# A change to a kernel

A Trainium2 kernel in Tile for eight cores. Each change is traced through the code before it is run; then its result is given, and at the end why.

## The inputs

From the reference program:

~~~python
kernel_name = 'mk_conv_seq_d2_conv_nchw512_r4_beae93'
~~~

The reference program's inputs, by name, type and shape, before any split over the cores:

~~~text
x: bfloat16 [16, 128, 32, 32]
L0_conv_norm_w: bfloat16 [128]
L0_conv_norm_b: bfloat16 [128]
L0_conv_qkv_w: bfloat16 [384, 128]
L0_conv_qkv_b: bfloat16 [384]
L0_conv_proj_w: bfloat16 [128, 128]
L0_conv_proj_b: bfloat16 [128]
L1_conv_norm1_w: bfloat16 [1, 128, 1, 1]
L1_conv_conv_w: bfloat16 [128, 128]
L1_conv_conv_b: bfloat16 [128]
L1_conv_norm2_w: bfloat16 [1, 128, 1, 1]
L1_conv_ffn_w1: bfloat16 [512, 128]
L1_conv_ffn_b1: bfloat16 [512]
L1_conv_ffn_w2: bfloat16 [128, 512]
L1_conv_ffn_b2: bfloat16 [128]
~~~

## The kernel

This version passes the check below.

~~~python
import concourse.bass as bass
import concourse.tile as tile
from concourse import mybir
from concourse.libnrt import (
    PhysicalAddress,
    get_dma_mask_from_physical,
    logical_to_physical_core_id,
)
F32 = mybir.dt.float32
BF16 = mybir.dt.bfloat16
I32 = mybir.dt.int32
ACTF = mybir.ActivationFunctionType
ALU = mybir.AluOpType
ET = mybir.EngineType
C = 128
L = 1024
NIMG = 2
BLOCKS = [(0, 0, 512), (0, 512, 512), (1, 0, 512), (1, 512, 256), (1, 768, 256)]
NB = len(BLOCKS)
LAG = 2
UG = 3
TAIL = [0, 4, 3, 4, 3, 4, 2, 3, 1, 4, 2, 3, 3, 2, 4, 0, 3, 2, 4, 2, 4, 1, 4, 3, 2, 4, 4, 3, 4]
WARM = (0, 6, 8)
SAFE = 82944.0
def input_shard_spec():
    return {"x": (("core_a", "core_b", "hbm"), None, None, None)}
def kernel(tc, ins, outs):
    nc = tc.nc
    ins = {k: v[tuple(slice(None) for _ in v.shape)] for k, v in ins.items()}
    out = outs[0][:, :, :, :]
    out_v = out.rearrange("(r i) c h w -> i c r (h w)", i=NIMG)
    x_v = ins["x"].rearrange("i c h w -> i c (h w)")
    from contextlib import ExitStack
    with ExitStack() as es:
        cst = es.enter_context(tc.tile_pool(name="cst", bufs=1))
        stg = es.enter_context(tc.tile_pool(name="stg", bufs=1))
        ppool = es.enter_context(tc.tile_pool(name="pp", bufs=6))
        wk = es.enter_context(tc.tile_pool(name="wk", bufs=2))
        wl = es.enter_context(tc.tile_pool(name="wl", bufs=1))
        fb = es.enter_context(tc.tile_pool(name="fb", bufs=2))
        ps_s = es.enter_context(
            tc.tile_pool(name="ps_s", bufs=2, space=bass.MemoryType.PSUM)
        )
        ps_m = es.enter_context(
            tc.tile_pool(name="ps_m", bufs=2, space=bass.MemoryType.PSUM)
        )
        def misc(shape=(C, 512), dt=F32):
            return ps_m.tile(list(shape), dt, name="misc", tag="m")
        def stile():
            return ps_s.tile([C, UG * 512], F32, name="sps", tag="s")
        recv = [stg.tile([C, 8, w], BF16, name=f"recv{b}") for b, (_, _, w) in enumerate(BLOCKS)]
        ysb = [stg.tile([C, w], BF16, name=f"ysb{b}") for b, (_, _, w) in enumerate(BLOCKS)]
        cc = es.enter_context(
            tc.collective(
                replica_groups=[list(range(8))],
                shared_outs=[r[:] for r in recv],
                sems=NB,
            )
        )
        ms = tc.manual_schedule(engines={ET.PE, ET.Activation, ET.DVE, ET.Pool})
        es.enter_context(ms)
        xs = [cst.tile([C, L], BF16, name=f"x{i}") for i in range(NIMG)]
        nc.sync.dma_start(out=xs[0][:, 0:512], in_=x_v[0, :, 0:512])
        nc.scalar.dma_start(out=xs[0][:, 512:1024], in_=x_v[0, :, 512:1024])
        qw_nat = cst.tile([C, 3, C], BF16, name="qw_nat")
        nc.sync.dma_start(
            out=qw_nat[:], in_=ins["L0_conv_qkv_w"].rearrange("(t p) c -> p t c", p=C)
        )
        NV = 11
        vecs = cst.tile([NV, C], BF16, name="vecs")
        vec_srcs = [
            ins["L0_conv_norm_w"],
            ins["L0_conv_norm_b"],
            ins["L0_conv_proj_b"],
            ins["L1_conv_conv_b"],
            ins["L1_conv_ffn_b2"],
            ins["L1_conv_norm1_w"].rearrange("a c h w -> (a c h w)"),
            ins["L1_conv_norm2_w"].rearrange("a c h w -> (a c h w)"),
        ]
        qb_row = cst.tile([1, 3 * C], BF16, name="qb_row")
        nc.scalar.dma_start(out=vecs[0:1, :], in_=vec_srcs[0][None, :])
        nc.sync.dma_start(out=vecs[1:2, :], in_=vec_srcs[1][None, :])
        nc.scalar.dma_start(out=qb_row[:], in_=ins["L0_conv_qkv_b"][None, :])
        nc.scalar.preload_act_table_set("exp_and_others")
        nc.sync.dma_start(out=xs[1][:], in_=x_v[1])
        for i in range(2, 7):
            nc.sync.dma_start(out=vecs[i : i + 1, :], in_=vec_srcs[i][None, :])
        nc.sync.dma_start(
            out=vecs[7:11, :], in_=ins["L1_conv_ffn_b1"].rearrange("(t c) -> t c", c=C)
        )
        pw_nat = cst.tile([C, C], BF16, name="pw_nat")
        nc.sync.dma_start(out=pw_nat[:], in_=ins["L0_conv_proj_w"])
        cw_nat = cst.tile([C, C], BF16, name="cw_nat")
        nc.sync.dma_start(out=cw_nat[:], in_=ins["L1_conv_conv_w"])
        w1_nat = cst.tile([C, 4, C], BF16, name="w1_nat")
        nc.sync.dma_start(
            out=w1_nat[:], in_=ins["L1_conv_ffn_w1"].rearrange("(t p) c -> p t c", p=C)
        )
        w2_nat = cst.tile([C, 4 * C], BF16, name="w2_nat")
        nc.sync.dma_start(out=w2_nat[:], in_=ins["L1_conv_ffn_w2"])
        ident = cst.tile([C, C], BF16, name="ident")
        identf = cst.tile([C, C], F32, name="identf")
        nc.gpsimd.memset(identf[:], 0.0)
        nc.gpsimd.affine_select(
            out=identf[:], in_=identf[:], compare_op=ALU.not_equal, fill=1.0, base=0,
            pattern=[[-1, C]], channel_multiplier=1,
        )
        neg_half = cst.tile([C, 8], F32, name="neg_half")
        nc.gpsimd.memset(neg_half[:], -0.5)
        vT = [[cst.tile([C, 4, 8, 32], BF16, name=f"vT{i}{h}") for h in range(2)] for i in range(NIMG)]
        pw_pad = cst.tile([C, 8, 32], BF16, name="pw_pad")
        mneg = cst.tile([C, 4, 4, 32], BF16, name="mneg")
        for h in range(2):
            nc.gpsimd.memset(vT[0][h][:, :, :, 16:32], 1.0)
        nc.gpsimd.memset(mneg[:], 0.0)
        nc.gpsimd.memset(pw_pad[:], 0.0)
        ones_b = cst.tile([C, C], BF16, name="ones_b")
        nc.vector.memset(ones_b[:], 1.0)
        junk = cst.tile([C, 512], BF16, name="junk")
        nc.vector.memset(junk[:], 0.0)
        mean_col = cst.tile([C, 1], BF16, name="mean_col")
        nc.vector.memset(mean_col[:], 1.0 / C)
        wqT = cst.tile([C, 8, 32], BF16, name="wqT")
        wkT = cst.tile([C, 8, 32], BF16, name="wkT")
        wvT = cst.tile([C, 8, 16], BF16, name="wvT")
        nc.vector.memset(wqT[:], 0.0)
        nc.vector.memset(wkT[:], 0.0)
        brow = cst.tile([1, 3, 8, 32], BF16, name="brow")
        nc.vector.memset(brow[:], 0.0)
        nc.vector.memset(brow[:, 1, :, 16:17], 1.0)
        nc.vector.tensor_copy(ident[:], identf[:])
        gsum = cst.tile([C, 32], F32, name="gsum")
        nc.vector.tensor_reduce(
            out=gsum[:], in_=identf[:].rearrange("p (g k) -> p g k", k=4),
            axis=mybir.AxisListType.X, op=ALU.add,
        )
        gmat = cst.tile([C, 32, 4], F32, name="gmat")
        nc.vector.tensor_scalar(
            out=gmat[:], in0=gsum[:, :, None].to_broadcast([C, 32, 4]),
            scalar1=0.25, scalar2=None, op0=ALU.mult,
        )
        hid = [[cst.tile([C, 512], BF16, name=f"hid{i}{h}") for h in range(2)] for i in range(NIMG)]
        qT = [
            [[cst.tile([C, 512], BF16, name=f"q{i}{g}{h}") for h in range(2)] for g in range(2)]
            for i in range(NIMG)
        ]
        kT = [
            [[cst.tile([C, 512], BF16, name=f"k{i}{g}{h}") for h in range(2)] for g in range(2)]
            for i in range(NIMG)
        ]
        vcol = cst.tile([C, NV], F32, name="vcol")
        bcol = cst.tile([C, 6], F32, name="bcol")
        bvb = cst.tile([C, 2], BF16, name="bvb")
        pbias = cst.tile([C, 1], F32, name="pbias")
        pwT = cst.tile([C, 2, C], BF16, name="pwT")
        cwT = cst.tile([C, C], BF16, name="cwT")
        w1T = cst.tile([C, 4 * C], BF16, name="w1T")
        w2T = cst.tile([C, 4, C], BF16, name="w2T")
        dsel = cst.tile([C, 4], BF16, name="dsel")
        hsel = cst.tile([C, 4], BF16, name="hsel")
        hselh = cst.tile([C, 4], F32, name="hselh")
        NW, NBB, PB, CB, B2, N1W, N2W, B1 = range(8)
        gnt = {}
        def gn_stats(i, h):
            if h == 0:
                gnt[i] = cst.tile([C, 2, 6], F32, name=f"bnst{i}")
            nc.vector.bn_stats(
                out=gnt[i][:, h, :], in_=xs[i][:, 512 * h : 512 * h + 512]
            )
        def gn_mm(i):
            st = gnt[i]
            mv = wk.tile([C, 2], F32, name="mv", tag="mv")
            nc.vector.bn_aggr(out=mv[:], in_=st[:].rearrange("p a b -> p (a b)"))
            st2 = wk.tile([C, 2], F32, name="st2", tag="st2")
            nc.vector.tensor_copy(st2[:, 0:1], mv[:, 0:1])
            nc.vector.scalar_tensor_tensor(
                out=st2[:, 1:2], in0=mv[:, 0:1], scalar=mv[:, 0:1], in1=mv[:, 1:2],
                op0=ALU.mult, op1=ALU.add,
            )
            gnt[i] = st2
        def gn_mm2(i):
            st2 = gnt[i]
            gps = misc((C, 2))
            nc.tensor.matmul(
                gps[:], lhsT=gmat[:].rearrange("p g k -> p (g k)"), rhs=st2[:],
                start=True, stop=True,
            )
            gm = wk.tile([C, 4], F32, name="gm", tag="gm")
            nc.vector.tensor_copy(gm[:, 0:2], gps[:])
            nc.vector.scalar_tensor_tensor(
                out=gm[:, 2:3], in0=gm[:, 0:1], scalar=gm[:, 0:1], in1=gm[:, 1:2],
                op0=ALU.mult, op1=ALU.subtract,
            )
            nc.vector.tensor_scalar(
                out=gm[:, 2:3], in0=gm[:, 2:3], scalar1=-1.0, scalar2=1e-5,
                op0=ALU.mult, op1=ALU.add,
            )
            rs = wk.tile([C, 3], F32, name="rs", tag="rs")
            nc.gpsimd.tensor_tensor(
                out=rs[:, 0:1], in0=gm[:, 2:3], in1=neg_half[:, 0:1], op=ALU.pow
            )
            gnt[i] = (gm, rs)
        def gn_scale(i):
            gm, rs = gnt[i]
            nc.vector.tensor_tensor(
                out=rs[:, 1:2], in0=rs[:, 0:1], in1=vcol[:, NW : NW + 1], op=ALU.mult
            )
            nc.vector.scalar_tensor_tensor(
                out=rs[:, 2:3], in0=gm[:, 0:1], scalar=rs[:, 1:2],
                in1=vcol[:, NBB : NBB + 1], op0=ALU.mult, op1=ALU.subtract,
            )
            for h in range(2):
                nc.vector.tensor_scalar(
                    out=hid[i][h][:],
                    in0=xs[i][:, 512 * h : 512 * h + 512],
                    scalar1=rs[:, 1:2], scalar2=rs[:, 2:3],
                    op0=ALU.mult, op1=ALU.subtract,
                )
        def qk_mm(dst_ps, i, s, g, h):
            w = (wqT, wkT)[s]
            nc.tensor.matmul(
                dst_ps,
                lhsT=w[:, 4 * g : 4 * g + 4, :].rearrange("c h k -> c (h k)"),
                rhs=hid[i][h][:], start=True, stop=True,
            )
        def qk_evac(src_ps, i, s, g, h, act=False):
            dst = (qT, kT)[s][i][g][h][:]
            bias = bcol[:, 2 * s + g : 2 * s + g + 1]
            if act:
                nc.scalar.activation(out=dst, in_=src_ps, func=ACTF.Identity, bias=bias)
            else:
                nc.vector.tensor_scalar(
                    out=dst, in0=src_ps, scalar1=bias, scalar2=None, op0=ALU.add,
                )
        def warm_up(sp, cols):
            nc.tensor.matmul(
                sp[:, 0:cols], lhsT=ones_b[:], rhs=junk[:, 0:cols],
                start=True, stop=True,
            )
        wt = stile()
        for r in range(22):
            warm_up(wt, 128)
        gn_stats(0, 0)
        gn_stats(0, 1)
        gn_mm(0)
        gn_mm2(0)
        for r in range(WARM[0]):
            warm_up(wt, 128)
        tp = misc((C, 3, C), BF16)
        for t in range(3):
            nc.tensor.transpose(tp[:, t, :], qw_nat[:, t, :], ident[:])
        tpv = tp[:].rearrange("c t (a) -> c (t a)").rearrange("c (h k) -> c h k", k=48)
        sa = misc((C, 256))
        vps = sa[:, 0:16].bitcast(BF16)
        nc.tensor.transpose(vps[:, 0:2], vecs[0:2, :], ident[0:2, 0:2])
        nc.vector.tensor_copy(wqT[:, :, 0:16], tpv[:, :, 0:16])
        nc.vector.tensor_copy(vcol[:, 0:2], vps[:, 0:2])
        qbv = qb_row[:].rearrange("p (h s k) -> p s h k", s=3, k=16)
        nc.vector.tensor_copy(brow[:, :, :, 0:16], qbv)
        nc.vector.tensor_copy(wkT[:, :, 0:16], tpv[:, :, 16:32])
        for s in range(3):
            for g in range(2):
                nc.tensor.matmul(
                    sa[:, 128 + 2 * s + g : 128 + 2 * s + g + 1],
                    lhsT=brow[:, s, 4 * g : 4 * g + 4, :].rearrange("p h k -> p (h k)"),
                    rhs=ones_b[0:1, 0:1],
                    start=True, stop=True,
                )
        for r in range(WARM[1]):
            warm_up(wt, 128)
        gn_scale(0)
        nc.vector.tensor_copy(bcol[:], sa[:, 128:134])
        nc.vector.tensor_copy(wvT[:], tpv[:, :, 32:48])
        sb = stile()
        sc = misc()
        qk_mm(sb[:, 0:512], 0, 0, 0, 0)
        qk_mm(sc[:], 0, 1, 0, 0)
        for r in range(WARM[2]):
            warm_up(wt, 128)
        qk_evac(sb[:, 0:512], 0, 0, 0, 0)
        qk_evac(sc[:], 0, 1, 0, 0, act=True)
        nc.vector.tensor_reduce(
            out=hselh[:], in_=identf[:].rearrange("p (j k) -> p j k", k=32),
            axis=mybir.AxisListType.X, op=ALU.add,
        )
        nc.vector.tensor_copy(hsel[:], hselh[:])
        nc.vector.tensor_copy(
            dsel[:], identf[:].rearrange("p (j k) -> p j k", k=32)[:, :, 16]
        )
        def f_qk(i, s, g, h):
            ps = misc()
            qk_mm(ps[:], i, s, g, h)
            qk_evac(ps[:], i, s, g, h)
        def f_v(i, half):
            ps = misc()
            for t in range(4):
                nc.tensor.matmul(
                    ps[:, 128 * t : 128 * t + 128],
                    lhsT=hid[i][half][:, 128 * t : 128 * t + 128],
                    rhs=wvT[:].rearrange("c h k -> c (h k)"),
                    start=True, stop=True,
                )
            nc.vector.tensor_copy(
                vT[i][half][:, :, :, 0:16],
                ps[:].rearrange("p (s h k) -> p s h k", s=4, h=8),
            )
        flag = [cst.tile([1, 1], I32, name=f"flag{i}") for i in range(NIMG)]
        nmx = [cst.tile([C, 2, 2, 2], F32, name=f"nmx{i}") for i in range(NIMG)]
        sqt = {}
        def f_square(i, s, g, h):
            src = (qT, kT)[s][i][g][h]
            t = wk.tile([C, 512], BF16, name="sq", tag=f"sq{s}{g}{h}", bufs=1)
            nc.vector.tensor_tensor(out=t[:], in0=src[:], in1=src[:], op=ALU.mult)
            sqt[(i, s, g, h)] = t
        def f_norm(i, parts):
            ps = misc((C, len(parts), 4, 4))
            for n_, (s, g, h) in enumerate(parts):
                for t in range(4):
                    nc.tensor.matmul(
                        ps[:, n_, t, :], lhsT=sqt[(i, s, g, h)][:, 128 * t : 128 * t + 128],
                        rhs=hsel[:], start=True, stop=True,
                    )
            for n_, (s, g, h) in enumerate(parts):
                nc.vector.tensor_reduce(
                    out=nmx[i][:, s, g, h : h + 1],
                    in_=ps[:, n_].rearrange("p t k -> p (t k)"),
                    axis=mybir.AxisListType.X, op=ALU.max,
                )
        def f_flag1(parts):
            mc = wk.tile([C, 2], BF16, name="mc", tag="mc")
            for s, ap in enumerate(parts):
                nc.vector.tensor_reduce(
                    out=mc[:, s : s + 1], in_=ap, axis=mybir.AxisListType.X, op=ALU.max
                )
            return mc
        def f_flag2(fl, mc):
            ps = misc((1, 2, C))
            for s in range(2):
                nc.tensor.matmul(
                    ps[:, s, :], lhsT=mc[:, s : s + 1], rhs=ident[:],
                    start=True, stop=True,
                )
            m2 = wk.tile([1, 4], F32, name="m2", tag="m2")
            nc.vector.tensor_reduce(
                out=m2[:, 0:2], in_=ps[:], axis=mybir.AxisListType.X, op=ALU.max,
            )
            nc.vector.tensor_tensor(
                out=m2[:, 2:3], in0=m2[:, 0:1], in1=m2[:, 1:2], op=ALU.mult
            )
            nc.vector.tensor_scalar(
                out=fl[:], in0=m2[:, 2:3], scalar1=SAFE, scalar2=None, op0=ALU.is_le,
            )
        def all_norms(i):
            return [nmx[i][:, s].rearrange("p g h -> p (g h)") for s in range(2)]
        def gen_pro0():
            f_v(0, 0)
            yield 0
            f_qk(0, 1, 0, 1)
            yield 1
            f_qk(0, 0, 1, 0)
            f_square(0, 0, 0, 0)
            f_square(0, 1, 0, 0)
            yield 1
            f_qk(0, 1, 1, 0)
            f_square(0, 1, 0, 1)
            f_square(0, 0, 1, 0)
            yield 1
            f_norm(0, [(0, 0, 0), (1, 0, 0), (1, 0, 1)])
            f_qk(0, 1, 1, 1)
            f_square(0, 1, 1, 0)
            yield 1
            f_norm(0, [(0, 1, 0), (1, 1, 0)])
            f_qk(0, 0, 0, 1)
            f_square(0, 1, 1, 1)
            yield 1
            f_v(0, 1)
            f_square(0, 0, 0, 1)
            yield 1
            f_norm(0, [(1, 1, 1), (0, 0, 1)])
            f_qk(0, 0, 1, 1)
            f_square(0, 0, 1, 1)
            yield 1
            f_norm(0, [(0, 1, 1)])
            mc = f_flag1(all_norms(0))
            yield 0
            f_flag2(flag[0], mc)
        def gen_w():
            vp = misc((C, 16), BF16)
            nc.tensor.transpose(vp[:, 0:NV], vecs[0:NV, :], ident[0:NV, 0:NV])
            nc.vector.tensor_copy(vcol[:, 2:NV], vp[:, 2:NV])
            nc.vector.tensor_copy(
                pw_pad[:, :, 0:16], pw_nat[:].rearrange("o (h k) -> o h k", k=16)
            )
            yield 1
            pp = misc((C, 2, C), BF16)
            for g in range(2):
                nc.tensor.transpose(
                    pp[:, g, :],
                    pw_pad[:, 4 * g : 4 * g + 4, :].rearrange("o h k -> o (h k)"),
                    ident[:],
                )
            nc.vector.tensor_copy(pwT[:], pp[:])
            nc.vector.tensor_copy(bvb[:], bcol[:, 4:6])
            yield 2
            pb = misc((C, 1))
            for g in range(2):
                nc.tensor.matmul(
                    pb[:], lhsT=pwT[:, g, :], rhs=bvb[:, g : g + 1],
                    start=(g == 0), stop=(g == 1),
                )
            nc.vector.tensor_tensor(
                out=pbias[:], in0=pb[:], in1=vcol[:, PB : PB + 1], op=ALU.add
            )
            yield 1
            cp = misc((C, C), BF16)
            nc.tensor.transpose(cp[:], cw_nat[:], ident[:])
            nc.vector.tensor_copy(cwT[:], cp[:])
            yield 1
            wp = misc((C, 4, C), BF16)
            for t in range(4):
                nc.tensor.transpose(wp[:, t, :], w1_nat[:, t, :], ident[:])
            nc.vector.tensor_scalar(
                out=w1T[:], in0=wp[:].rearrange("c t h -> c (t h)"),
                scalar1=vcol[:, N2W : N2W + 1], scalar2=None, op0=ALU.mult,
            )
            yield 1
            wp2 = misc((C, 4, C), BF16)
            for t in range(4):
                nc.tensor.transpose(wp2[:, t, :], w2_nat[:, C * t : C * t + C], ident[:])
            nc.vector.tensor_copy(w2T[:], wp2[:])
            yield 1
        def gen_img1():
            for h in range(2):
                nc.gpsimd.memset(vT[1][h][:, :, :, 16:32], 1.0)
            gn_stats(1, 0)
            gn_stats(1, 1)
            yield 1
            gn_mm(1)
            yield 1
            gn_mm2(1)
            yield 2
            gn_scale(1)
            yield 2
            for g in range(2):
                for s in range(2):
                    for h in range(2):
                        f_qk(1, s, g, h)
                        yield 1
                        f_square(1, s, g, h)
                f_v(1, g)
                yield 2
                f_norm(1, [(0, g, 0), (0, g, 1)])
                yield 1
                f_norm(1, [(1, g, 0), (1, g, 1)])
                yield 1
            mc = f_flag1(all_norms(1))
            yield 1
            f_flag2(flag[1], mc)
        def put_max(i, parts):
            for g, hf in parts:
                mxs = fb.tile([C, 4, 4], F32, name="mxs", tag="mxs")
                for j in range(4):
                    rows = slice(32 * j, 32 * j + 32)
                    for tt in range(4):
                        sp = stile()
                        for h in range(2):
                            nc.tensor.matmul(
                                sp[:, 512 * h : 512 * h + 512],
                                lhsT=qT[i][g][hf][rows, 128 * tt : 128 * tt + 128],
                                rhs=kT[i][g][h][rows, :],
                                start=True, stop=True,
                            )
                        nc.vector.tensor_reduce(
                            out=mxs[:, tt, j : j + 1], in_=sp[:, 0:1024],
                            axis=mybir.AxisListType.X, op=ALU.max,
                        )
                nc.vector.tensor_scalar(
                    out=mneg[:, :, :, 16], in0=mxs[:], scalar1=-1.0, scalar2=None,
                    op0=ALU.mult,
                )
                sp = stile()
                for tt in range(4):
                    nc.tensor.matmul(
                        sp[:, 128 * tt : 128 * tt + 128],
                        lhsT=mneg[:, tt].rearrange("p h k -> p (h k)"),
                        rhs=ident[:], start=True, stop=True,
                    )
                qs = qT[i][g][hf][:]
                nc.vector.tensor_tensor(out=qs, in0=sp[:, 0:512], in1=qs, op=ALU.add)
        def unless_safe(fl, engines):
            safe = nc.values_load(
                fl[:], engines=engines, min_val=0, max_val=1,
                skip_runtime_bounds_check_because="result of a comparison",
            )
            return tc.If(safe == 0, preferred_fallthrough_block=False)
        an_t = {}
        def gen_norm(b, g, pv):
            w = BLOCKS[b][2]
            nt = w // C
            pvs = wk.tile([C, 512], BF16, name="pvs", tag="pvs")
            nc.vector.tensor_copy(pvs[:, 0:w], pv[:, 0:w])
            yield 1
            dps = misc((C, 4, 4))
            for t in range(nt):
                nc.tensor.matmul(
                    dps[:, t, :], lhsT=pvs[:, C * t : C * t + C], rhs=dsel[:],
                    start=True, stop=True,
                )
            rt = wk.tile([C, 4, 4], F32, name="rt", tag="rt")
            nc.vector.reciprocal(rt[:, 0:nt], dps[:, 0:nt])
            rx = wk.tile([C, 4, 4, 32], BF16, name="rx", tag="rx")
            nc.gpsimd.tensor_copy(
                rx[:, 0:nt], rt[:, 0:nt, :, None].to_broadcast([C, nt, 4, 32])
            )
            yield 2
            rb = misc()
            for t in range(nt):
                nc.tensor.matmul(
                    rb[:, C * t : C * t + C],
                    lhsT=rx[:, t].rearrange("p j k -> p (j k)"),
                    rhs=ident[:], start=True, stop=True,
                )
            an = wk.tile([C, 512], BF16, name=f"an{g}", tag=f"an{g}")
            nc.vector.tensor_tensor(
                out=an[:, 0:w], in0=pvs[:, 0:w], in1=rb[:, 0:w], op=ALU.mult
            )
            an_t[(b, g)] = an
            yield 2
        def rms(b, src, nm, wcol=None):
            w = BLOCKS[b][2]
            nt = w // C
            sq = wk.tile([C, 512], BF16, name="rsq", tag="rsq")
            nc.vector.tensor_tensor(out=sq[:, 0:w], in0=src[:], in1=src[:], op=ALU.mult)
            yield 2
            mp = misc((C, 4))
            for t in range(nt):
                nc.tensor.matmul(
                    mp[:, t : t + 1], lhsT=sq[:, C * t : C * t + C], rhs=mean_col[:],
                    start=True, stop=True,
                )
            me = wk.tile([C, 4], F32, name="me", tag="me")
            nc.vector.tensor_scalar(
                out=me[:, 0:nt], in0=mp[:, 0:nt], scalar1=1e-8, scalar2=None, op0=ALU.add
            )
            rr = wk.tile([C, 4], BF16, name="rr", tag="rr")
            nc.gpsimd.tensor_tensor(
                out=rr[:, 0:nt], in0=me[:, 0:nt], in1=neg_half[:, 0:nt], op=ALU.pow
            )
            yield 3
            rb = misc()
            for t in range(nt):
                nc.tensor.matmul(
                    rb[:, C * t : C * t + C],
                    lhsT=rr[:, t : t + 1].to_broadcast([C, C]),
                    rhs=ident[:], start=True, stop=True,
                )
            xn = wl.tile([C, w], BF16, name=f"xn{nm}{b}")
            if wcol is None:
                nc.vector.tensor_tensor(out=xn[:], in0=src[:], in1=rb[:, 0:w], op=ALU.mult)
            else:
                nc.vector.scalar_tensor_tensor(
                    out=xn[:], in0=src[:], scalar=wcol, in1=rb[:, 0:w],
                    op0=ALU.mult, op1=ALU.mult,
                )
            rms_out[(b, nm)] = xn
        rms_out = {}
        def gen_l1(b):
            i, t0, w = BLOCKS[b]
            pp = misc()
            for g in range(2):
                nc.tensor.matmul(
                    pp[:, 0:w], lhsT=pwT[:, g, :], rhs=an_t[(b, g)][:, 0:w],
                    start=(g == 0), stop=(g == 1),
                )
            x1 = wl.tile([C, w], F32, name=f"x1{b}")
            nc.vector.scalar_tensor_tensor(
                out=x1[:], in0=pp[:, 0:w], scalar=pbias[:], in1=xs[i][:, t0 : t0 + w],
                op0=ALU.add, op1=ALU.add,
            )
            yield from rms(b, x1, "a", vcol[:, N1W : N1W + 1])
            yield "gate"
            h1 = wl.tile([C, w], BF16, name=f"h1{b}")
            nc.scalar.activation(out=h1[:], in_=rms_out[(b, "a")][:], func=ACTF.Gelu)
            yield 1
            cp = misc()
            nc.tensor.matmul(cp[:, 0:w], lhsT=cwT[:], rhs=h1[:], start=True, stop=True)
            x2 = wl.tile([C, w], F32, name=f"x2{b}")
            nc.vector.scalar_tensor_tensor(
                out=x2[:], in0=cp[:, 0:w], scalar=vcol[:, CB : CB + 1], in1=x1[:],
                op0=ALU.add, op1=ALU.add,
            )
            yield from rms(b, x2, "b")
            yield "gate"
            xn2 = rms_out[(b, "b")]
            h2 = wl.tile([C, 4, w], BF16, name=f"h2{b}")
            per = UG * 512 // w
            for t0_ in range(0, 4, per):
                n = min(per, 4 - t0_)
                fp = stile()
                for t in range(n):
                    o = fp[:, w * t : w * t + w]
                    nc.tensor.matmul(
                        o, lhsT=w1T[:, C * (t0_ + t) : C * (t0_ + t) + C], rhs=xn2[:],
                        start=True, stop=True,
                    )
                for t in range(n):
                    nc.scalar.activation(
                        out=h2[:, t0_ + t, :], in_=fp[:, w * t : w * t + w],
                        func=ACTF.Gelu, bias=vcol[:, B1 + t0_ + t : B1 + t0_ + t + 1],
                    )
            yield 2
            yp = misc()
            for t in range(4):
                nc.tensor.matmul(
                    yp[:, 0:w], lhsT=w2T[:, t, :], rhs=h2[:, t, :],
                    start=(t == 0), stop=(t == 3),
                )
            nc.vector.scalar_tensor_tensor(
                out=ysb[b][:], in0=yp[:, 0:w], scalar=vcol[:, B2 : B2 + 1], in1=x2[:],
                op0=ALU.add, op1=ALU.add,
            )
            send(b)
        def send(b):
            i, t0, w = BLOCKS[b]
            cols = slice(t0, t0 + w)
            for arm in tc.SwitchCoreId([ET.Pool, ET.SP]):
                rank = arm.logical % 8
                base = arm.logical - rank
                phys = [
                    logical_to_physical_core_id(base + r, arm.node_id_4)
                    for r in range(8)
                ]
                me = arm.pa.phys
                if rank == 0:
                    cc.wait_entry_barrier(synchronizes=[recv[b][:]])
                    nc.sync.dma_start(out=out_v[i, :, 0, cols], in_=ysb[b][:])
                    total = sum(
                        get_dma_mask_from_physical(phys[r], me).bit_count()
                        for r in range(1, 8)
                    )
                    cc.wait_inc(cc.sems[b], total, acquire=[recv[b][:]])
                    nc.sync.dma_start(
                        out=out_v[i, :, 1:8, cols], in_=recv[b][:, 1:8, :]
                    )
                else:
                    pa = PhysicalAddress.from_phys(phys[0], node_id=arm.node_id_4)
                    cc.remote_dma(
                        recv[b][:, rank, :], ysb[b][:],
                        remote_sem=cc.sems[b], pid=pa.pnc, routing_id=pa.rid,
                        dma_engine_mask=get_dma_mask_from_physical(me, phys[0]),
                    )
        units = [
            (b, g, sg, j)
            for b in range(NB) for g in range(2)
            for sg in range(8 * BLOCKS[b][2] // 512) for j in range(4)
        ]
        groups = [units[n : n + UG] for n in range(0, len(units), UG)]
        NS = len(groups)
        ptiles = {}
        pvt = {}
        last_step = {}
        for n, grp in enumerate(groups):
            for u in grp:
                last_step[u[0]] = n
        def emit_s(n, pt=None, warm=0):
            sp = stile()
            if warm:
                warm_up(sp, warm)
            for u, (b, g, sg, j) in enumerate(groups[n]):
                i, t0, w = BLOCKS[b]
                for k in range(512 // w):
                    st = sg * (512 // w) + k
                    nc.tensor.matmul(
                        sp[:, 512 * u + w * k : 512 * u + w * k + w],
                        lhsT=kT[i][g][st // 4][
                            32 * j : 32 * j + 32, 128 * (st % 4) : 128 * (st % 4) + 128
                        ],
                        rhs=qT[i][g][t0 // 512][32 * j : 32 * j + 32, t0 % 512 : t0 % 512 + w],
                        start=True, stop=True,
                    )
            if pt is None:
                pt = ppool.tile([C, UG * 512], BF16, name="pt", tag="pt")
            w = 512 * len(groups[n])
            nc.scalar.activation(
                out=pt[:, 0:w], in_=sp[:, 0:w], func=ACTF.Exp, scale=0.25
            )
            return pt
        def emit_pv(n, pt):
            for u, (b, g, sg, j) in enumerate(groups[n]):
                i, t0, w = BLOCKS[b]
                if (b, g) not in pvt:
                    pvt[(b, g)] = misc()
                pv = pvt[(b, g)]
                for k in range(512 // w):
                    st = sg * (512 // w) + k
                    nc.tensor.matmul(
                        pv[32 * j : 32 * j + 32, 0:w],
                        lhsT=vT[i][st // 4][:, st % 4, 4 * g + j, :],
                        rhs=pt[:, 512 * u + w * k : 512 * u + w * k + w],
                        start=(st == 0), stop=(st == 7),
                        skip_group_check=True,
                    )
                    if (st, j) == (7, 3):
                        post.append((b, g, pv))
        post = []
        fill = {}
        gated = {}
        def add(name, gen, n, prio):
            fill[name] = [gen, n, prio]
        def run(name, n):
            f = fill[name]
            r = next(f[0], "end")
            if r == "end":
                del fill[name]
            elif r == "gate":
                gated[name] = fill.pop(name)
            else:
                f[1] = n + r
            return r
        def open_gate(name, n):
            f = gated.pop(name)
            f[1] = n
            f[2] = 30 + name
            fill[name] = f
        def chain(b, g, pv):
            yield from gen_norm(b, g, pv)
            if g == 1:
                yield from gen_l1(b)
        def do_post(n):
            while post:
                b, g, pv = post.pop(0)
                name = b if g == 1 else (b, 0)
                add(name, chain(b, g, pv), n, -1)
                run(name, n)
                if g == 1:
                    fill[name][2] = 5 + b
        def fillers(n, k):
            for _ in range(k):
                ready = [(f[2], f[1], nm) for nm, f in fill.items() if f[1] <= n]
                if not ready:
                    return
                nm = min(ready, key=lambda r: r[0:2])[2]
                run(nm, n)
        G1 = 40
        MID = 62
        add("pro0", gen_pro0(), 0, -2)
        for n in range(NS):
            ptiles[n] = emit_s(n, warm=512 if n > 0 else 0)
            if n >= LAG:
                emit_pv(n - LAG, ptiles.pop(n - LAG))
            if n == 8:
                with unless_safe(flag[0], [ET.PE, ET.DVE, ET.Activation]):
                    put_max(0, [(0, 0)])
                    for r in range(n + 1):
                        if r in ptiles:
                            emit_s(r, ptiles[r])
                        else:
                            pt = fb.tile([C, UG * 512], BF16, name="rpt", tag="rpt")
                            emit_s(r, pt)
                            emit_pv(r, pt)
            if n == 9:
                with unless_safe(flag[0], [ET.PE, ET.DVE]):
                    put_max(0, [(1, 0)])
            if n == 15:
                with unless_safe(flag[0], [ET.PE, ET.DVE]):
                    put_max(0, [(0, 1), (1, 1)])
            if n == G1:
                assert "i1" not in fill, "i1"
                with unless_safe(flag[1], [ET.PE, ET.DVE]):
                    put_max(1, [(0, 0), (0, 1)])
            if n == G1 + 5:
                with unless_safe(flag[1], [ET.PE, ET.DVE]):
                    put_max(1, [(1, 0), (1, 1)])
            nb = len(post)
            do_post(n)
            if not nb:
                fillers(n, 2 if n in (0, 7) else 1)
            if n == 8:
                add("w", gen_w(), n, 0)
            if n == 8:
                add("i1", gen_img1(), n, -0.5)
            if n == MID:
                for nm in sorted(gated):
                    open_gate(nm, n)
                    run(nm, n)
        for n in range(NS - LAG, NS):
            emit_pv(n, ptiles.pop(n))
        do_post(NS)
        for nm in [z for z in fill if isinstance(z, tuple)]:
            while nm in fill:
                run(nm, NS)
        for b in TAIL:
            if b in gated:
                open_gate(b, NS)
            run(b, NS)
        assert not fill and not gated, (list(fill), list(gated))
~~~

## The check

Each version is built for the chip and then run in the instruction-level simulator with its race detector on. The run must end, and the outputs must be finite and agree with the reference within bounds. A version can fail by a data race, a semaphore race, a deadlock, NaN or inf, wrong values, a read of memory that it has not written, or a refusal by the build. The simulator fills memory that was never written with NaN and refuses most reads of bytes that still belong to an earlier tile. Tile gives a tile its slot at its first write; tiles of one tag take their slots in the order in which the code first writes them, while other ready work may be reordered; a deadlock over slots is found when the kernel is built. The race detector takes semaphore waits and drains, with what follows from them, as order. Queue order serves between TensorE's matmuls and transposes, except in the row-tile case below; on another engine it does not order a compute instruction's write after an earlier compute instruction's read, whatever the distance. It also counts as data races, when nothing orders them, two engines on one PSUM bank and 32-partition quadrant, reads included; two matmuls from different row tiles of one tiling mode into one bank and quadrant; and two Pool instructions in which different Q7 cores both read or both write the same 16 partitions, the cores being counted from each operand's start partition. A wait on an engine's compute instruction covers its earlier compute instructions. Most reads of SBUF or PSUM bytes last written under another tensor's name are refused, padding included.

## Change 1, to the kernel above

~~~diff
--- before.py
+++ after.py
@@ -21,6 +21,7 @@
 UG = 3
 TAIL = [0, 4, 3, 4, 3, 4, 2, 3, 1, 4, 2, 3, 3, 2, 4, 0, 3, 2, 4, 2, 4, 1, 4, 3, 2, 4, 4, 3, 4]
 WARM = (0, 6, 8)
+WARM_COLS = {False: 512, True: 256}
 SAFE = 82944.0
 def input_shard_spec():
     return {"x": (("core_a", "core_b", "hbm"), None, None, None)}
@@ -305,33 +306,28 @@
                 ps[:].rearrange("p (s h k) -> p s h k", s=4, h=8),
             )
         flag = [cst.tile([1, 1], I32, name=f"flag{i}") for i in range(NIMG)]
-        nmx = [cst.tile([C, 2, 2, 2], F32, name=f"nmx{i}") for i in range(NIMG)]
         sqt = {}
         def f_square(i, s, g, h):
             src = (qT, kT)[s][i][g][h]
             t = wk.tile([C, 512], BF16, name="sq", tag=f"sq{s}{g}{h}", bufs=1)
             nc.vector.tensor_tensor(out=t[:], in0=src[:], in1=src[:], op=ALU.mult)
             sqt[(i, s, g, h)] = t
-        def f_norm(i, parts):
-            ps = misc((C, len(parts), 4, 4))
-            for n_, (s, g, h) in enumerate(parts):
-                for t in range(4):
-                    nc.tensor.matmul(
-                        ps[:, n_, t, :], lhsT=sqt[(i, s, g, h)][:, 128 * t : 128 * t + 128],
-                        rhs=hsel[:], start=True, stop=True,
-                    )
-            for n_, (s, g, h) in enumerate(parts):
-                nc.vector.tensor_reduce(
-                    out=nmx[i][:, s, g, h : h + 1],
-                    in_=ps[:, n_].rearrange("p t k -> p (t k)"),
-                    axis=mybir.AxisListType.X, op=ALU.max,
-                )
-        def f_flag1(parts):
+        def f_norm(i):
+            ps = misc((C, 2, 2, 2, 4, 4))
+            for s in range(2):
+                for g in range(2):
+                    for h in range(2):
+                        for t in range(4):
+                            nc.tensor.matmul(
+                                ps[:, s, g, h, t, :],
+                                lhsT=sqt[(i, s, g, h)][:, 128 * t : 128 * t + 128],
+                                rhs=hsel[:], start=True, stop=True,
+                            )
             mc = wk.tile([C, 2], BF16, name="mc", tag="mc")
-            for s, ap in enumerate(parts):
-                nc.vector.tensor_reduce(
-                    out=mc[:, s : s + 1], in_=ap, axis=mybir.AxisListType.X, op=ALU.max
-                )
+            nc.vector.tensor_reduce(
+                out=mc[:], in_=ps[:].rearrange("p s g h t k -> p s (g h t k)"),
+                axis=mybir.AxisListType.X, op=ALU.max,
+            )
             return mc
         def f_flag2(fl, mc):
             ps = misc((1, 2, C))
@@ -350,8 +346,6 @@
             nc.vector.tensor_scalar(
                 out=fl[:], in0=m2[:, 2:3], scalar1=SAFE, scalar2=None, op0=ALU.is_le,
             )
-        def all_norms(i):
-            return [nmx[i][:, s].rearrange("p g h -> p (g h)") for s in range(2)]
         def gen_pro0():
             f_v(0, 0)
             yield 0
@@ -365,24 +359,20 @@
             f_square(0, 1, 0, 1)
             f_square(0, 0, 1, 0)
             yield 1
-            f_norm(0, [(0, 0, 0), (1, 0, 0), (1, 0, 1)])
             f_qk(0, 1, 1, 1)
             f_square(0, 1, 1, 0)
             yield 1
-            f_norm(0, [(0, 1, 0), (1, 1, 0)])
             f_qk(0, 0, 0, 1)
             f_square(0, 1, 1, 1)
             yield 1
             f_v(0, 1)
             f_square(0, 0, 0, 1)
             yield 1
-            f_norm(0, [(1, 1, 1), (0, 0, 1)])
             f_qk(0, 0, 1, 1)
             f_square(0, 0, 1, 1)
             yield 1
-            f_norm(0, [(0, 1, 1)])
-            mc = f_flag1(all_norms(0))
-            yield 0
+            mc = f_norm(0)
+            yield 1
             f_flag2(flag[0], mc)
         def gen_w():
             vp = misc((C, 16), BF16)
@@ -448,37 +438,34 @@
                         yield 1
                         f_square(1, s, g, h)
                 f_v(1, g)
-                yield 2
-                f_norm(1, [(0, g, 0), (0, g, 1)])
                 yield 1
-                f_norm(1, [(1, g, 0), (1, g, 1)])
-                yield 1
-            mc = f_flag1(all_norms(1))
-            yield 1
+            yield 1
+            mc = f_norm(1)
+            yield 2
             f_flag2(flag[1], mc)
-        def put_max(i, parts):
+        def put_max(i, parts, sp):
             for g, hf in parts:
-                mxs = fb.tile([C, 4, 4], F32, name="mxs", tag="mxs")
+                mxs = fb.tile([C, 4, 4, 2], F32, name="mxs", tag="mxs")
                 for j in range(4):
                     rows = slice(32 * j, 32 * j + 32)
                     for tt in range(4):
-                        sp = stile()
                         for h in range(2):
                             nc.tensor.matmul(
-                                sp[:, 512 * h : 512 * h + 512],
-                                lhsT=qT[i][g][hf][rows, 128 * tt : 128 * tt + 128],
-                                rhs=kT[i][g][h][rows, :],
-                                start=True, stop=True,
+                                sp[:], lhsT=qT[i][g][hf][rows, 128 * tt : 128 * tt + 128],
+                                rhs=kT[i][g][h][rows, :], start=True, stop=True,
                             )
-                        nc.vector.tensor_reduce(
-                            out=mxs[:, tt, j : j + 1], in_=sp[:, 0:1024],
-                            axis=mybir.AxisListType.X, op=ALU.max,
-                        )
+                            nc.vector.tensor_reduce(
+                                out=mxs[:, tt, j, h : h + 1], in_=sp[:],
+                                axis=mybir.AxisListType.X, op=ALU.max,
+                            )
+                nc.vector.tensor_reduce(
+                    out=mneg[:, :, :, 16], in_=mxs[:], axis=mybir.AxisListType.X,
+                    op=ALU.max,
+                )
                 nc.vector.tensor_scalar(
-                    out=mneg[:, :, :, 16], in0=mxs[:], scalar1=-1.0, scalar2=None,
-                    op0=ALU.mult,
-                )
-                sp = stile()
+                    out=mneg[:, :, :, 16], in0=mneg[:, :, :, 16], scalar1=-1.0,
+                    scalar2=None, op0=ALU.mult,
+                )
                 for tt in range(4):
                     nc.tensor.matmul(
                         sp[:, 128 * tt : 128 * tt + 128],
@@ -486,7 +473,7 @@
                         rhs=ident[:], start=True, stop=True,
                     )
                 qs = qT[i][g][hf][:]
-                nc.vector.tensor_tensor(out=qs, in0=sp[:, 0:512], in1=qs, op=ALU.add)
+                nc.vector.tensor_tensor(out=qs, in0=sp[:], in1=qs, op=ALU.add)
         def unless_safe(fl, engines):
             safe = nc.values_load(
                 fl[:], engines=engines, min_val=0, max_val=1,
@@ -654,7 +641,8 @@
             for b in range(NB) for g in range(2)
             for sg in range(8 * BLOCKS[b][2] // 512) for j in range(4)
         ]
-        groups = [units[n : n + UG] for n in range(0, len(units), UG)]
+        cuts = list(range(0, 32, UG)) + list(range(32, len(units) + UG, UG))
+        groups = [units[a:z] for a, z in zip(cuts[:-1], cuts[1:])]
         NS = len(groups)
         ptiles = {}
         pvt = {}
@@ -662,29 +650,35 @@
         for n, grp in enumerate(groups):
             for u in grp:
                 last_step[u[0]] = n
-        def emit_s(n, pt=None, warm=0):
+        def s_unit(dst, unit):
+            b, g, sg, j = unit
+            i, t0, w = BLOCKS[b]
+            for k in range(512 // w):
+                st = sg * (512 // w) + k
+                nc.tensor.matmul(
+                    dst[:, w * k : w * k + w],
+                    lhsT=kT[i][g][st // 4][
+                        32 * j : 32 * j + 32, 128 * (st % 4) : 128 * (st % 4) + 128
+                    ],
+                    rhs=qT[i][g][t0 // 512][32 * j : 32 * j + 32, t0 % 512 : t0 % 512 + w],
+                    start=True, stop=True,
+                )
+        def exp_act(dst, src):
+            nc.scalar.activation(out=dst, in_=src, func=ACTF.Exp, scale=0.25)
+        def emit_s(n, warm=0):
             sp = stile()
             if warm:
                 warm_up(sp, warm)
-            for u, (b, g, sg, j) in enumerate(groups[n]):
-                i, t0, w = BLOCKS[b]
-                for k in range(512 // w):
-                    st = sg * (512 // w) + k
-                    nc.tensor.matmul(
-                        sp[:, 512 * u + w * k : 512 * u + w * k + w],
-                        lhsT=kT[i][g][st // 4][
-                            32 * j : 32 * j + 32, 128 * (st % 4) : 128 * (st % 4) + 128
-                        ],
-                        rhs=qT[i][g][t0 // 512][32 * j : 32 * j + 32, t0 % 512 : t0 % 512 + w],
-                        start=True, stop=True,
-                    )
-            if pt is None:
-                pt = ppool.tile([C, UG * 512], BF16, name="pt", tag="pt")
+            for u, unit in enumerate(groups[n]):
+                s_unit(sp[:, 512 * u : 512 * u + 512], unit)
+            pt = ppool.tile([C, UG * 512], BF16, name="pt", tag="pt")
             w = 512 * len(groups[n])
-            nc.scalar.activation(
-                out=pt[:, 0:w], in_=sp[:, 0:w], func=ACTF.Exp, scale=0.25
-            )
+            exp_act(pt[:, 0:w], sp[:, 0:w])
             return pt
+        def redo_s(n, pt, sp):
+            for u, unit in enumerate(groups[n]):
+                s_unit(sp, unit)
+                exp_act(pt[:, 512 * u : 512 * u + 512], sp[:])
         def emit_pv(n, pt):
             for u, (b, g, sg, j) in enumerate(groups[n]):
                 i, t0, w = BLOCKS[b]
@@ -735,49 +729,55 @@
                 if g == 1:
                     fill[name][2] = 5 + b
         def fillers(n, k):
+            big = False
             for _ in range(k):
                 ready = [(f[2], f[1], nm) for nm, f in fill.items() if f[1] <= n]
                 if not ready:
-                    return
+                    break
                 nm = min(ready, key=lambda r: r[0:2])[2]
+                big = big or nm in ("pro0", "i1") or isinstance(nm, int)
                 run(nm, n)
+            return big
         G1 = 40
         MID = 62
         add("pro0", gen_pro0(), 0, -2)
+        heavy = False
         for n in range(NS):
-            ptiles[n] = emit_s(n, warm=512 if n > 0 else 0)
+            ptiles[n] = emit_s(n, warm=WARM_COLS[heavy] if n > 0 else 0)
+            heavy = False
             if n >= LAG:
                 emit_pv(n - LAG, ptiles.pop(n - LAG))
-            if n == 8:
+            if n == 9:
                 with unless_safe(flag[0], [ET.PE, ET.DVE, ET.Activation]):
-                    put_max(0, [(0, 0)])
+                    sp = misc()
+                    put_max(0, [(0, 0)], sp)
                     for r in range(n + 1):
                         if r in ptiles:
-                            emit_s(r, ptiles[r])
+                            redo_s(r, ptiles[r], sp)
                         else:
                             pt = fb.tile([C, UG * 512], BF16, name="rpt", tag="rpt")
-                            emit_s(r, pt)
+                            redo_s(r, pt, sp)
                             emit_pv(r, pt)
-            if n == 9:
+            if n == 10:
                 with unless_safe(flag[0], [ET.PE, ET.DVE]):
-                    put_max(0, [(1, 0)])
-            if n == 15:
+                    put_max(0, [(1, 0)], misc())
+            if n == 16:
                 with unless_safe(flag[0], [ET.PE, ET.DVE]):
-                    put_max(0, [(0, 1), (1, 1)])
+                    put_max(0, [(0, 1), (1, 1)], misc())
             if n == G1:
                 assert "i1" not in fill, "i1"
                 with unless_safe(flag[1], [ET.PE, ET.DVE]):
-                    put_max(1, [(0, 0), (0, 1)])
+                    put_max(1, [(0, 0), (0, 1)], misc())
             if n == G1 + 5:
                 with unless_safe(flag[1], [ET.PE, ET.DVE]):
-                    put_max(1, [(1, 0), (1, 1)])
+                    put_max(1, [(1, 0), (1, 1)], misc())
             nb = len(post)
             do_post(n)
             if not nb:
-                fillers(n, 2 if n in (0, 7) else 1)
-            if n == 8:
+                heavy = fillers(n, 2 if n == 0 else 1)
+            if n == 9:
                 add("w", gen_w(), n, 0)
-            if n == 8:
+            if n == 7:
                 add("i1", gen_img1(), n, -0.5)
             if n == MID:
                 for nm in sorted(gated):
~~~

### Trace

1. Hunks in order.
   - `WARM_COLS` gives the warm matmul 512 or 256 columns.
   - `nmx`, the partial `f_norm` calls, `f_flag1` and `all_norms` go. One `f_norm(i)` fills a misc tile [C,2,2,2,4,4] and reduces it to `mc`.
   - `gen_pro0` and `gen_img1` get new yields.
   - `put_max` takes an `sp` from tag "m" and works one 512-column half at a time. `mxs` becomes [C,4,4,2] and `mneg` is reduced, then negated.
   - `cuts` regroups units, and `s_unit`, `exp_act` and `redo_s` split `emit_s`.
   - `fillers` returns a bool.
   - The If blocks move from n = 8, 9, 15 to 9, 10, 16. `w` is added at 9 and `i1` at 7.

2. Groups. `range(0,32,3)` gives 0..30 (11 values); `range(32,259,3)` gives 32..257 (76 values). That makes 87 cuts, so NS = 86. Group 10 is units 30 and 31, group 11 is 32..34, group 85 is `units[254:257]` = 254, 255. Every unit is covered once and no group is empty. Group 10's exp writes pt[:, 0:1024], and its PV reads exactly those columns.

3. pro0.
   - n=0 runs two segments (`yield 0`), so kT(0,0,1) exists.
   - n=1, 2, 3, 4 make q(1,0), k(1,0), k(1,1), q(0,1). n=5 makes vT[0][1]. n=6 makes q(1,1) and its square.
   - n=7 runs `f_norm(0)`, and n=8 runs `f_flag2` (priority -2 beats i1).
   - The If at 9 loads a written flag. Group 5 is the first to read kT(0,0,1), and `emit_pv(5)`, at n=7, reads vT[0][1] made at n=5.

4. `f_norm`: 8·16 = 128 fp32 = 512 bytes, one bank. The 32 matmuls fill all 128 columns before `ps[:]` is read whole. The rearrange merges contiguous dims, giving [C,2,64] to [C,2]. All eight `sqt` entries exist for each image; in image 1 the last square is made in the segment holding `f_v(1, 1)`, two runs before `f_norm(1)`. Tags `sq…` have one buffer, and image 0's tiles are read at n=7, before image 1's first square at 18. That closes.

5. Does the new one-bank `sp` in `put_max` let two row tiles collide? j changes from 0 to 1 on the same bank. Between any two such matmuls stands `tensor_reduce(... in_=sp[:])`, which waits for the first, and the second matmul overwrites what it reads, so it waits for the reduce. The chain PE, DVE, PE orders them by semaphore. In `redo_s` the same chain runs through `exp_act(... sp[:])` on ScalarE. All w are 512 there, so one matmul per unit.

6. `mxs[:, tt, j, h : h + 1]` covers all 32 elements before the reduce to `mneg[:, :, :, 16]`. Rounding to bf16 and then negating equals negating and then rounding. The other columns of `mneg` are the memset zeros. PSUM is only read by DVE and ACT here, and written by PE in fp32.

7. Redo at n=9. `emit_pv(7)` has popped group 7, so 8 and 9 are in `ptiles`. Groups 0..7 are redone and accumulated again; st=0 carries `start=True` in each column quadrant, so the old sums go. Groups 8 and 9 are rewritten in place before any PV reads them. Units reach 29 at most, all of (0,0), and group 7 ends at 23, so no second post for (7,3). q(0,0,0) changes before all redone S. Group 10 uses it afterwards. Group 11 (g=1) comes after the If at 10; block 1 starts in group 21, after 16; block 2 starts at group 43, after 40; its g=1 starts at group 53, after 45.

8. Could `misc()` inside the Ifs starve, with two slots? At 9 and 10 pv(0,0) holds one; the flag2 tile is already consumed by DVE. At 16 only pv(0,1) is open, since pv(0,0) was copied at 12. At 40 pv(1,1) is open. At 45 pv(2,0) is open, and pv(1,1) was copied at 44. One slot is free each time. Groups holding two pv tiles (21 at n=23, 80 at n=82) have no If, and the copy follows with no misc between. The engine lists match: ACT only appears in the block at 9.

9. i1: runs at 9, 10, 11, 14, 16, 18, 19, 20, 21, 22, 24..29, then flag2 at 31 (12 and 23 are posts; 13, 15, 17 go to (0,0)). `assert "i1" not in fill` holds at 40. w: 30, 32, 36, 38, 40, 41, 42. Block 0 first needs `pwT` and `pbias` in its fourth run at 45, which is after w. b0 gates at 50 and b1 at 57, both before MID = 62. For pvs, b0 holds one slot from 23 to 43, (1,0) the other from 34 to 37, and b1 asks at 44: free.

10. `TAIL` is unchanged while posts may shift, so does it still count right? A block chain has 12 runs, and TAIL holds 2, 2, 6, 8, 11 for blocks 0..4.
   - From 62: both r7. b0 r8 63, b1 r8 64, b0 r9 65, post b2 66, b2 r2 67, b0 r10 68, b2 r3 69, b1 r9 70, post (3,0) 71.
   - (3,0) 72, b2 r4 73, (3,0) 74, b2 r5 75, post b3 76, (3,0) ends 77, b2 r6 78, b3 r2 79, b1 r10 80, b3 r3 81.
   - Post (4,0) 82, (4,0) 83, b3 r4 84, (4,0) 85.
   - Left over: 2, 2, 6, 8 and, after `do_post(NS)`, 11. Every count matches, so no KeyError and no failing assert.

11. Slots in the tail: a third `rr` is written by Pool before the oldest is read in PE order, but the PE read does not depend on that write, so no cycle forms.

12. Warm-up: `WARM_COLS[heavy]` gets a real bool, since `big or nm in (...) or isinstance(...)` yields one. 256 columns lie within unit 0's later 512-column `start=True` write, and the exp reads only unit columns. No unwritten byte is read. `s_unit(sp, unit)` slices a tile, the other call an AP, and both take `[:, a:b]`.

13. Weighing: no fault was found. The riskiest new access is the single bank shared by all row tiles in `put_max` and `redo_s`; it closes on the reduce or exp that reads `sp[:]` between every two matmuls of different row tiles. Next is the fixed `TAIL`, whose counts come out right. The forecast is that the version passes.

Verdict before the run: it passes the check (chance of passing: 87 in 100).

### Result

The version passed the check.

## Why change 1 passed

A near version deadlocked:

~~~text
concourse.bass_interp.DeadlockException: Deadlock detected!
Tile misc_749 (needed by I-747, BassTileConditionalBlock from kernel.py::765) is waiting for a slot of tag 'm' of pool 'ps_m' (bufs=2); only 1 of that tag's slots is held (by misc_350), but this control-flow block can't start until as many are free as its body uses.
If the tiles on a line above must be live at the same time, raise bufs= for their tag or give some of them another tag.
Core 0, ins I-854, InstBNStatsAggregate from kernel.py::174 deadlocked waiting for instruction I-747, BassTileConditionalBlock from kernel.py::765 to start in instruction I-854
[cut]
~~~

From that version to this one (the hunks that bear on the fault; one other is left out):

~~~diff
--- before.py
+++ after.py
@@ -444,5 +444,5 @@
             yield 2
             f_flag2(flag[1], mc)
-        def put_max(i, parts):
+        def put_max(i, parts, sp):
             for g, hf in parts:
                 mxs = fb.tile([C, 4, 4, 2], F32, name="mxs", tag="mxs")
@@ -451,5 +451,4 @@
                     for tt in range(4):
                         for h in range(2):
-                            sp = misc()
                             nc.tensor.matmul(
                                 sp[:], lhsT=qT[i][g][hf][rows, 128 * tt : 128 * tt + 128],
@@ -468,5 +467,4 @@
                     scalar2=None, op0=ALU.mult,
                 )
-                sp = misc()
                 for tt in range(4):
                     nc.tensor.matmul(
@@ -678,7 +676,6 @@
             exp_act(pt[:, 0:w], sp[:, 0:w])
             return pt
-        def redo_s(n, pt):
+        def redo_s(n, pt, sp):
             for u, unit in enumerate(groups[n]):
-                sp = misc()
                 s_unit(sp, unit)
                 exp_act(pt[:, 512 * u : 512 * u + 512], sp[:])
@@ -754,25 +750,26 @@
             if n == 9:
                 with unless_safe(flag[0], [ET.PE, ET.DVE, ET.Activation]):
-                    put_max(0, [(0, 0)])
+                    sp = misc()
+                    put_max(0, [(0, 0)], sp)
                     for r in range(n + 1):
                         if r in ptiles:
-                            redo_s(r, ptiles[r])
+                            redo_s(r, ptiles[r], sp)
                         else:
                             pt = fb.tile([C, UG * 512], BF16, name="rpt", tag="rpt")
-                            redo_s(r, pt)
+                            redo_s(r, pt, sp)
                             emit_pv(r, pt)
             if n == 10:
                 with unless_safe(flag[0], [ET.PE, ET.DVE]):
-                    put_max(0, [(1, 0)])
+                    put_max(0, [(1, 0)], misc())
             if n == 16:
                 with unless_safe(flag[0], [ET.PE, ET.DVE]):
-                    put_max(0, [(0, 1), (1, 1)])
+                    put_max(0, [(0, 1), (1, 1)], misc())
             if n == G1:
                 assert "i1" not in fill, "i1"
                 with unless_safe(flag[1], [ET.PE, ET.DVE]):
-                    put_max(1, [(0, 0), (0, 1)])
+                    put_max(1, [(0, 0), (0, 1)], misc())
             if n == G1 + 5:
                 with unless_safe(flag[1], [ET.PE, ET.DVE]):
-                    put_max(1, [(1, 0), (1, 1)])
+                    put_max(1, [(1, 0), (1, 1)], misc())
             nb = len(post)
             do_post(n)
~~~

The place most likely to break is the use of tag "m" inside the If blocks. The pool `ps_m` has `bufs=2`. In each block where `put_max` runs, one slot is already held by the open PV accumulator: pv(0,0) at n == 9, for example.

The passing version writes one new misc tile per block, `sp = misc()` or the argument `misc()`, and passes it to `put_max` and `redo_s`. The body then needs one free slot, and one is free.

The near version called `misc()` inside the `for h` loop, again before the `mneg` matmuls, and per unit in `redo_s`. Its message states the deciding rule: only one slot is held, by misc_350, "but this control-flow block can't start until as many are free as its body uses". One of the two slots was free and the block still could not start, so its body needs both. The message names line 765, and by the header of the diff's last hunk that line is the `with` under `if n == 10:`. misc_350 is likely pv(0,0), the PV tile open there, whose later matmuls and copy are coded after the block, so the two slots are never free at once.

Sharing one bank between row tiles is kept sound by the reader between any two of them: `tensor_reduce(... in_=sp[:])` in `put_max`, `exp_act(..., sp[:])` in `redo_s`. Each must finish before the next matmul overwrites `sp`.

On a chip. No chip run of this version is shown, and a pass in the simulator leaves that open.

The trace in hindsight. The forecast was right. Step 8 decided it, counting one held PV slot and one needed slot at each If; step 5 closed the row-tile risk.

Step 8 names only groups 21 and 80 as holding two pv tiles. Groups 32, 53, 64 and 69 hold two as well, at n = 34, 55, 66 and 71. None of these has an If either, so the conclusion stands.

Step 12 is loose in "unit 0's later 512-column `start=True` write": in blocks 3 and 4, where w is 256, the unit is written by two 256-column matmuls. The warm columns are still overwritten before the exp reads them.

Step 11 reasons without quoted lines. The pass settles this slot doubt.

To carry over. When PSUM tiles of a tag with few buffers are written inside an If, count the slots the whole body uses, beyond those its tiles already hold, against those left by tiles live across the block; where `manual_schedule` keeps the reader behind the block, a held slot whose reader comes after the block cannot be waited for.
